# A change to a kernel

A Trainium2 kernel in Tile. Each change is traced through the code before it is run; then its result is given, and at the end why.

## The inputs

The reference program's inputs, by name, type and shape:

~~~text
x: float32 [8, 512, 256]
ctx_1024: float32 [8, 512, 256]
mask_1x1xSxS2_ik0: int32 [1, 1, 512, 512]
g_xattn: float32 [1]
g_ffn: float32 [1]
L0_xattn_wq: float32 [256, 256]
L0_xattn_bq: float32 [256]
L0_xattn_wk: float32 [256, 256]
L0_xattn_bk: float32 [256]
L0_xattn_wv: float32 [256, 256]
L0_xattn_bv: float32 [256]
L0_xattn_wo: float32 [256, 256]
L0_xattn_bo: float32 [256]
L0_ffn_router_w: float32 [256, 8]
L0_ffn_router_b: float32 [8]
L0_ffn_expert_up: float32 [8, 1024, 256]
L0_ffn_expert_down: float32 [8, 256, 1024]
~~~

## The kernel

This version passes the check below.

~~~python
from collections import deque
from contextlib import ExitStack
import concourse.bass as bass
import concourse.tile as tile
from concourse import mybir
from concourse.masks import make_identity
from concourse._compat import with_exitstack
F32 = mybir.dt.float32
I32 = mybir.dt.int32
U32 = mybir.dt.uint32
AF = mybir.ActivationFunctionType
ALU = mybir.AluOpType
AX = mybir.AxisListType
PSUM = bass.MemoryType.PSUM
P = 128
B, S, D = 8, 512, 256
H, DH = 16, 16
E, FF = 8, 1024
DC = D // P
QT = S // P
FC = FF // P
EPS = 1e-5
NEG = -1e9
RSQRT_MAGIC = 1597463007.0
@with_exitstack
def flamingo_layer(ctx: ExitStack, tc: tile.TileContext, a: dict, out: bass.AP):
    nc = tc.nc
    const = ctx.enter_context(tc.tile_pool(name="const", bufs=1))
    keep = ctx.enter_context(tc.tile_pool(name="keep", bufs=1))
    wpool = ctx.enter_context(tc.tile_pool(name="experts", bufs=2))
    def fixed(shape, name, dtype=F32):
        return const.tile(shape, dtype, tag=name, name=name)
    xs = [keep.tile([P, QT, D], F32, tag=f"x{b}", name=f"x{b}") for b in range(B)]
    x2T = [keep.tile([P, DC, S], F32, tag=f"x2T{b}", name=f"x2T{b}") for b in range(B)]
    comb = [keep.tile([P, QT, E], F32, tag=f"comb{b}", name=f"comb{b}") for b in range(B)]
    def token_rows(ap, b):
        return ap[b * S : (b + 1) * S, :].rearrange("(t p) d -> p t d", p=P)
    def load_x(b):
        nc.sync.dma_start(out=xs[b], in_=token_rows(a["x"], b))
    experts = {}
    def load_expert(e):
        up = wpool.tile([P, DC, FF], F32, tag="up", name=f"up{e}")
        down = wpool.tile([P, FC, D], F32, tag="down", name=f"down{e}")
        nc.sync.dma_start(out=up, in_=a["upT"][e].rearrange("(c p) f -> p c f", p=P))
        nc.sync.dma_start(out=down, in_=a["downT"][e].rearrange("(c p) d -> p c d", p=P))
        experts[e] = (up, down)
    load_x(0)
    w = {}
    for n in ("wqT", "wkT", "wvT", "woT"):
        w[n] = fixed([P, DC, D], n)
    bq = fixed([P, DC], "bq")
    bk = fixed([P, DC], "bk")
    bv = fixed([P, D], "bv")
    bo = fixed([P, D], "bo")
    rw = fixed([P, DC, E], "rw")
    rb = fixed([P, E], "rb")
    gates = fixed([P, 2], "gates")
    tg = fixed([P, 2], "tg")
    def load_w(n):
        nc.sync.dma_start(out=w[n], in_=a[n].rearrange("(c p) d -> p c d", p=P))
    nc.gpsimd.dma_start(out=bq, in_=a["bq"])
    nc.gpsimd.dma_start(out=bk, in_=a["bk"])
    nc.gpsimd.dma_start(out=bv, in_=a["bv"].partition_broadcast(P))
    nc.gpsimd.dma_start(out=bo, in_=a["bo"].partition_broadcast(P))
    nc.gpsimd.dma_start(out=rb, in_=a["rb"].partition_broadcast(P))
    nc.gpsimd.dma_start(out=gates[:, 0:1], in_=a["g_xattn"].partition_broadcast(P))
    nc.gpsimd.dma_start(out=gates[:, 1:2], in_=a["g_ffn"].partition_broadcast(P))
    nc.gpsimd.dma_start(out=rw, in_=a["rw"].rearrange("(c p) e -> p c e", p=P))
    ident = fixed([P, P], "ident")
    make_identity(nc, ident)
    ones = fixed([P, P], "ones")
    nc.gpsimd.memset(ones, 1.0)
    iota_i = fixed([P, E], "iota_i", I32)
    nc.gpsimd.iota(iota_i, pattern=[[1, E]], base=0, channel_multiplier=0)
    iota = fixed([P, E], "iota")
    nc.vector.tensor_copy(iota, iota_i)
    nc.scalar.activation(tg, gates, AF.Tanh)
    half = fixed([P, 2], "half")
    ident_v = ident.rearrange("p (g r i) -> p g r i", r=2, i=DH)
    for r in range(2):
        nc.vector.tensor_reduce(half[:, r : r + 1], ident_v[:, :, r, :], AX.XY, ALU.add)
    nc.vector.tensor_scalar(half, half, 1.0 / DH**0.5, None, ALU.mult)
    negm = fixed([P, QT, S], "negm")
    qscale = fixed([P, 2, S], "qscale")
    with ExitStack() as att:
        pool = lambda name, bufs, **kw: att.enter_context(tc.tile_pool(name=name, bufs=bufs, **kw))
        p2 = pool("att2", 2)
        p4 = pool("att4", 3)
        small = pool("small", 4)
        ps_s = pool("ps_s", 3, space=PSUM)
        ps_g = pool("ps_g", 3, space=PSUM)
        ps_av = pool("ps_av", 2, space=PSUM)
        def bank(name):
            return ps_g.tile([P, 512], F32, tag="g", name=name)
        ctxs = {}
        def load_ctx(b):
            t = p2.tile([P, DC, S], F32, tag="ctxT", name=f"ctxT{b}")
            nc.sync.dma_start(out=t, in_=a["ctxT"][b].rearrange("(c p) s -> p c s", p=P))
            ctxs[b] = t
        load_w("wkT")
        load_ctx(0)
        load_w("wqT")
        mask_i = p2.tile([P, QT, S], I32, tag="q", name="mask_i")
        nc.sync.dma_start(out=mask_i, in_=a["mask"].rearrange("(t p) k -> p t k", p=P))
        load_w("wvT")
        load_w("woT")
        nc.vector.tensor_scalar(negm, mask_i, 0.0, NEG, ALU.is_equal, ALU.mult)
        some = fixed([P, QT], "some")
        nc.vector.tensor_reduce(some, negm, AX.X, ALU.max)
        nc.vector.tensor_scalar(some, some, NEG / 2, None, ALU.is_gt)
        some_ps = bank("some_ps")
        for t in range(QT):
            diag = small.tile([P, P], F32, tag="diag", name=f"diag{t}")
            nc.vector.tensor_scalar(diag, ident, some[:, t : t + 1], None, ALU.mult)
            nc.tensor.matmul(some_ps[:, t * P : (t + 1) * P], lhsT=ones, rhs=diag, start=True, stop=True)
        for r in range(2):
            nc.vector.tensor_scalar(qscale[:, r, :], some_ps, half[:, r : r + 1], None, ALU.mult)
        def layernorm_scale(b, which):
            nm = f"{which}_{b}"
            mv = small.tile([P, QT, 2], F32, tag="mv", name=f"mv_{nm}")
            for t in range(QT):
                st = small.tile([P, 6], F32, tag="st", name=f"st_{nm}_{t}")
                nc.vector.bn_stats(st, xs[b][:, t, :])
                nc.vector.bn_aggr(mv[:, t, :], st)
            v = small.tile([P, QT], F32, tag="var", name=f"var_{nm}")
            nc.vector.tensor_scalar(v, mv[:, :, 1], EPS, None, ALU.add)
            y = small.tile([P, QT], F32, tag="rstd", name=f"rstd_{nm}")
            nc.vector.tensor_scalar(y.bitcast(I32), v.bitcast(I32), -0.5, RSQRT_MAGIC, ALU.mult, ALU.add)
            for i in range(3):
                yy = small.tile([P, QT], F32, tag="yy", name=f"yy_{nm}_{i}")
                nc.vector.tensor_tensor(yy, y, y, ALU.mult)
                hv = small.tile([P, QT], F32, tag="hv", name=f"hv_{nm}_{i}")
                nc.vector.scalar_tensor_tensor(hv, yy, -0.5, v, ALU.mult, ALU.mult)
                y2 = small.tile([P, QT], F32, tag="rstd", name=f"rstd_{nm}_{i}")
                nc.vector.scalar_tensor_tensor(y2, hv, 1.5, y, ALU.add, ALU.mult)
                y = y2
            return mv, y
        def normalized_T(b, which, dst):
            said = {}
            def stats():
                said["mv"], said["rstd"] = layernorm_scale(b, which)
                said["xn"] = p2.tile([P, QT, D], F32, tag="xn", name=f"xn_{which}_{b}")
            def scale(t):
                nc.vector.tensor_scalar(
                    said["xn"][:, t, :], xs[b][:, t, :],
                    said["mv"][:, t, 0:1], said["rstd"][:, t : t + 1], ALU.subtract, ALU.mult,
                )
            def turn(c):
                ps = bank(f"xnT_ps_{which}_{b}_{c}")
                for t in range(QT):
                    nc.tensor.transpose(ps[:, t * P : (t + 1) * P], said["xn"][:, t, c * P : (c + 1) * P], ident)
                nc.scalar.copy(dst[:, c, :], ps)
            return (
                [stats]
                + [lambda t=t: scale(t) for t in range(QT)]
                + [lambda c=c: turn(c) for c in range(DC)]
            )
        qkv = {}
        def prepare(b):
            xnT = p2.tile([P, DC, S], F32, tag="xnT", name=f"xnT{b}")
            kT = p2.tile([P, DC, S], F32, tag="kT", name=f"kT{b}")
            q = p2.tile([P, 2, DC, S], F32, tag="q", name=f"q{b}")
            v = p2.tile([P, QT, D], F32, tag="v", name=f"v{b}")
            qkv[b] = (q, kT, v)
            ctxT = ctxs[b]
            def project(wt, src, c, name):
                ps = bank(f"{name}_ps_{b}_{c}")
                for dc in range(DC):
                    nc.tensor.matmul(
                        ps, lhsT=w[wt][:, dc, c * P : (c + 1) * P], rhs=src[:, dc, :],
                        start=(dc == 0), stop=(dc == DC - 1),
                    )
                return ps
            def keys(c):
                ps = project("wkT", ctxT, c, "k")
                nc.scalar.activation(kT[:, c, :], ps, AF.Identity, bias=bk[:, c : c + 1])
            def queries(c):
                ps = project("wqT", xnT, c, "q")
                for r in range(2):
                    nc.vector.scalar_tensor_tensor(
                        q[:, r, c, :], ps, bq[:, c : c + 1], qscale[:, r, :], ALU.add, ALU.mult
                    )
            def values(t):
                ps = bank(f"v_ps_{b}_{t}")
                for dc in range(DC):
                    nc.tensor.matmul(
                        ps[:, :D], lhsT=ctxT[:, dc, t * P : (t + 1) * P], rhs=w["wvT"][:, dc, :],
                        start=(dc == 0), stop=(dc == DC - 1),
                    )
                nc.vector.tensor_tensor(v[:, t, :], ps[:, :D], bv, ALU.add)
            return (
                [lambda c=c: keys(c) for c in range(DC)]
                + normalized_T(b, "a", xnT)
                + [lambda c=c: queries(c) for c in range(DC)]
                + [lambda t=t: values(t) for t in range(QT)]
            )
        def over_e(ap):
            return ap.unsqueeze(2).to_broadcast([P, QT, E])
        def over_t(ap):
            return ap.unsqueeze(1).to_broadcast([P, QT, E])
        def finish(b):
            def route():
                def t3(name, dtype=F32):
                    return small.tile([P, QT, E], dtype, tag=name, name=f"{name}{b}", bufs=2)
                def t2(name):
                    return small.tile([P, QT], F32, tag=name, name=f"{name}{b}", bufs=2)
                ps = bank(f"route_ps{b}")
                for t in range(QT):
                    for dc in range(DC):
                        nc.tensor.matmul(
                            ps[:, t * E : (t + 1) * E], lhsT=x2T[b][:, dc, t * P : (t + 1) * P], rhs=rw[:, dc, :],
                            start=(dc == 0), stop=(dc == DC - 1),
                        )
                lg = t3("lg")
                nc.vector.tensor_tensor(
                    lg, ps[:, : QT * E].rearrange("p (t e) -> p t e", e=E), over_t(rb), ALU.add
                )
                mx = t2("mx")
                nc.vector.tensor_reduce(mx, lg, AX.X, ALU.max)
                nc.vector.tensor_tensor(lg, lg, over_e(mx), ALU.subtract)
                pr = t3("pr")
                nc.scalar.activation(pr, lg, AF.Exp)
                sm = t2("sm")
                nc.vector.tensor_reduce(sm, pr, AX.X, ALU.add)
                rs = t2("rs")
                nc.vector.reciprocal(rs, sm)
                nc.vector.tensor_tensor(pr, pr, over_e(rs), ALU.mult)
                top = t3("top")
                idx = t3("idx", U32)
                for t in range(QT):
                    nc.vector.max(top[:, t, :], pr[:, t, :])
                    nc.vector.max_index(idx[:, t, :], top[:, t, :], pr[:, t, :])
                ix = t3("ix")
                nc.vector.tensor_copy(ix, idx)
                parts = []
                for i in range(2):
                    c = t3(f"pick{i}")
                    nc.vector.tensor_tensor(c, over_t(iota), over_e(ix[:, :, i]), ALU.is_equal)
                    nc.vector.tensor_tensor(c, c, over_e(top[:, :, i]), ALU.mult)
                    parts.append(c)
                nc.vector.tensor_tensor(comb[b], parts[0], parts[1], ALU.add)
                nc.vector.tensor_scalar(comb[b], comb[b], tg[:, 1:2], None, ALU.mult)
            return normalized_T(b, "f", x2T[b]) + [route]
        def scores(b, t, h, rowsum):
            q, kT, _ = qkv[b]
            c, j, r = h // 8, (h % 8) // 2, h % 2
            lo = 32 * j
            ps = ps_s.tile([P, S], F32, tag="s", name=f"s_{b}_{t}_{h}")
            nc.tensor.matmul(
                ps, lhsT=q[lo : lo + 32, r, c, t * P : (t + 1) * P], rhs=kT[lo : lo + 32, c, :],
                start=True, stop=True,
            )
            pe = p4.tile([P, S], F32, tag="pe", name=f"pe_{b}_{t}_{h}", bufs=5)
            nmax = small.tile([P, 1], F32, tag="nmax", name=f"nmax_{b}_{t}_{h}", bufs=6)
            nc.vector.tensor_tensor_reduce(
                pe, ps, negm[:, t, :], scale=-1.0, scalar=3.0e38, op0=ALU.add, op1=ALU.min, accum_out=nmax
            )
            nc.scalar.activation(pe, pe, AF.Exp, bias=nmax, scale=-1.0, accum_out=rowsum[:, h : h + 1])
            return pe
        def weigh(b, t, h, pe, av, on_scalar):
            _, _, v = qkv[b]
            ps = bank(f"pT_ps_{b}_{t}_{h}")
            for k in range(QT):
                nc.tensor.transpose(ps[:, k * P : (k + 1) * P], pe[:, k * P : (k + 1) * P], ident)
            pT = p4.tile([P, S], F32, tag="pT", name=f"pT_{b}_{t}_{h}")
            if on_scalar:
                nc.scalar.copy(pT, ps)
            else:
                nc.vector.tensor_copy(pT, ps)
            for k in range(QT):
                nc.tensor.matmul(
                    av[:, h * DH : (h + 1) * DH], lhsT=pT[:, k * P : (k + 1) * P],
                    rhs=v[:, k, h * DH : (h + 1) * DH], start=(k == 0), stop=(k == QT - 1),
                )
        def project_out(b, t, av, rowsum):
            said = {}
            def norm():
                rinv = small.tile([P, H], F32, tag="rinv", name=f"rinv_{b}_{t}")
                nc.vector.reciprocal(rinv, rowsum)
                o = p2.tile([P, H, DH], F32, tag="o", name=f"o_{b}_{t}")
                nc.vector.tensor_tensor(
                    o, av.rearrange("p (h d) -> p h d", d=DH), rinv.unsqueeze(2).to_broadcast([P, H, DH]), ALU.mult
                )
                said["o"] = o.rearrange("p h d -> p (h d)")
            def turn():
                ps = bank(f"oT_ps_{b}_{t}")
                for c in range(DC):
                    nc.tensor.transpose(ps[:, c * P : (c + 1) * P], said["o"][:, c * P : (c + 1) * P], ident)
                oT = p2.tile([P, DC, P], F32, tag="oT", name=f"oT_{b}_{t}")
                nc.scalar.copy(oT.rearrange("p c q -> p (c q)"), ps[:, :D])
                said["oT"] = oT
            def add():
                ps = bank(f"proj_ps_{b}_{t}")
                for c in range(DC):
                    nc.tensor.matmul(
                        ps[:, :D], lhsT=said["oT"][:, c, :], rhs=w["woT"][:, c, :],
                        start=(c == 0), stop=(c == DC - 1),
                    )
                y = p2.tile([P, D], F32, tag="y", name=f"y_{b}_{t}")
                nc.vector.tensor_tensor(y, ps[:, :D], bo, ALU.add)
                nc.vector.scalar_tensor_tensor(
                    xs[b][:, t, :], y, tg[:, 0:1], xs[b][:, t, :], ALU.mult, ALU.add
                )
            return [norm, turn, add]
        ORDER = [8 * c + 2 * j + r for c in range(2) for r in range(2) for j in range(4)]
        BEHIND = 2
        waiting = deque()
        steps = deque()
        def second_stage():
            args, last = waiting.popleft()
            weigh(*args)
            if last is not None:
                soon.extend(project_out(*last))
        soon = deque()
        for step in prepare(0):
            step()
        n = 0
        for b in range(B):
            if b + 1 < B:
                load_x(b + 1)
                load_ctx(b + 1)
            if b == 1:
                load_expert(0)
                load_expert(1)
            later = deque(prepare(b + 1)) if b + 1 < B else deque()
            for t in range(QT):
                rowsum = small.tile([P, H], F32, tag="rowsum", name=f"rowsum_{b}_{t}")
                av = ps_av.tile([P, D], F32, tag="av", name=f"av_{b}_{t}")
                for i, h in enumerate(ORDER):
                    pe = scores(b, t, h, rowsum)
                    last = (b, t, av, rowsum) if i == H - 1 else None
                    waiting.append(((b, t, h, pe, av, n % 2 == 0), last))
                    n += 1
                    if len(waiting) > BEHIND:
                        second_stage()
                    if soon:
                        soon.popleft()()
                        if not soon and t == 0 and b > 0:
                            steps.extend(finish(b - 1))
                    elif steps and n % 2:
                        steps.popleft()()
                    elif later and t > 0 and n % 2:
                        later.popleft()()
            while steps:
                steps.popleft()()
            while later:
                later.popleft()()
        while waiting:
            second_stage()
        while soon:
            soon.popleft()()
        for step in finish(B - 1):
            step()
    with tc.tile_pool(name="hT", bufs=2) as hpool, tc.tile_pool(
        name="ps_h", bufs=4, space=PSUM
    ) as ps_h, tc.tile_pool(name="ps_o", bufs=4, space=PSUM) as ps_o:
        def go_up(e, b):
            up = experts[e][0]
            hT = hpool.tile([P, FC, S], F32, tag="hT", name=f"hT_{e}_{b}")
            for f in range(FC):
                ps = ps_h.tile([P, S], F32, tag="h", name=f"h_ps_{e}_{b}_{f}")
                for dc in range(DC):
                    nc.tensor.matmul(
                        ps, lhsT=up[:, dc, f * P : (f + 1) * P], rhs=x2T[b][:, dc, :],
                        start=(dc == 0), stop=(dc == DC - 1),
                    )
                nc.scalar.activation(hT[:, f, :], ps, AF.Gelu)
            return hT
        def go_down(e, b, hT):
            down = experts[e][1]
            for t in range(QT):
                ps = ps_o.tile([P, D], F32, tag="o", name=f"o_ps_{e}_{b}_{t}")
                for f in range(FC):
                    nc.tensor.matmul(
                        ps, lhsT=hT[:, f, t * P : (t + 1) * P], rhs=down[:, f, :],
                        start=(f == 0), stop=(f == FC - 1),
                    )
                nc.vector.scalar_tensor_tensor(
                    xs[b][:, t, :], ps, comb[b][:, t, e : e + 1], xs[b][:, t, :], ALU.mult, ALU.add
                )
            if e == E - 1:
                nc.sync.dma_start(out=token_rows(out, b), in_=xs[b])
        behind = None
        for e in range(E):
            for b in range(B):
                hT = go_up(e, b)
                if behind is not None:
                    go_down(*behind)
                    if b == 0 and 0 < e < E - 1:
                        load_expert(e + 1)
                behind = (e, b, hT)
        go_down(*behind)
def kernel(**inputs):
    import numpy as np
    import concourse.bacc as bacc
    from concourse.bass_utils import run_bass_kernel_spmd
    def flat(name, *shape):
        return np.ascontiguousarray(inputs[name]).reshape(*shape)
    def turned(name, *axes):
        return np.ascontiguousarray(np.asarray(inputs[name]).transpose(*axes))
    given = {
        "x": flat("x", B * S, D),
        "ctxT": turned("ctx_1024", 0, 2, 1),
        "mask": flat("mask_1x1xSxS2_ik0", S, S),
        "g_xattn": flat("g_xattn", 1),
        "g_ffn": flat("g_ffn", 1),
        "wqT": turned("L0_xattn_wq", 1, 0),
        "wkT": turned("L0_xattn_wk", 1, 0),
        "wvT": turned("L0_xattn_wv", 1, 0),
        "woT": turned("L0_xattn_wo", 1, 0),
        "bq": np.ascontiguousarray(flat("L0_xattn_bq", DC, P).T),
        "bk": np.ascontiguousarray(flat("L0_xattn_bk", DC, P).T),
        "bv": flat("L0_xattn_bv", D),
        "bo": flat("L0_xattn_bo", D),
        "rw": flat("L0_ffn_router_w", D, E),
        "rb": flat("L0_ffn_router_b", E),
        "upT": turned("L0_ffn_expert_up", 0, 2, 1),
        "downT": turned("L0_ffn_expert_down", 0, 2, 1),
    }
    nc = bacc.Bacc("TRN2", target_bir_lowering=False, num_devices=1)
    arrays, args = {}, {}
    for name, v in given.items():
        arrays[f"in_{name}"] = v
        args[name] = nc.dram_tensor(f"in_{name}", v.shape, mybir.dt.from_np(v.dtype), kind="ExternalInput").ap()
    out = nc.dram_tensor("out_0", (B * S, D), F32, kind="ExternalOutput").ap()
    with tile.TileContext(nc) as tc:
        flamingo_layer(tc, args, out)
    r = run_bass_kernel_spmd(nc, [arrays], core_ids=[0])
    return r.results[0]["out_0"].reshape(B, S, D)
~~~

## The check

Each version is built for the chip and then run in the instruction-level simulator with its race detector on. The run must end, and the outputs must be finite and agree with the reference within bounds. A version can fail by a data race, a semaphore race, a deadlock, NaN or inf, wrong values, a read of memory that it has not written, or a refusal by the build. The simulator fills memory that was never written with NaN and refuses most reads of bytes that still belong to an earlier tile. Tile gives a tile its slot at its first write; tiles of one tag take their slots in the order in which the code first writes them, while other ready work may be reordered; a deadlock over slots is found when the kernel is built. The race detector takes semaphore waits and drains, with what follows from them, as order. Queue order serves between TensorE's matmuls and transposes, except in the row-tile case below; on another engine it does not order a compute instruction's write after an earlier compute instruction's read, whatever the distance. It also counts as data races, when nothing orders them, two engines on one PSUM bank and 32-partition quadrant, reads included; two matmuls from different row tiles of one tiling mode into one bank and quadrant; and two Pool instructions in which different Q7 cores both read or both write the same 16 partitions, the cores being counted from each operand's start partition. A wait on an engine's compute instruction covers its earlier compute instructions. Most reads of SBUF or PSUM bytes last written under another tensor's name are refused, padding included.

## Change 1, to the kernel above

~~~diff
--- before.py
+++ after.py
@@ -27,7 +27,7 @@
     nc = tc.nc
     const = ctx.enter_context(tc.tile_pool(name="const", bufs=1))
     keep = ctx.enter_context(tc.tile_pool(name="keep", bufs=1))
-    wpool = ctx.enter_context(tc.tile_pool(name="experts", bufs=2))
+    first = ctx.enter_context(tc.tile_pool(name="expert0", bufs=1))
     def fixed(shape, name, dtype=F32):
         return const.tile(shape, dtype, tag=name, name=name)
     xs = [keep.tile([P, QT, D], F32, tag=f"x{b}", name=f"x{b}") for b in range(B)]
@@ -38,9 +38,9 @@
     def load_x(b):
         nc.sync.dma_start(out=xs[b], in_=token_rows(a["x"], b))
     experts = {}
-    def load_expert(e):
-        up = wpool.tile([P, DC, FF], F32, tag="up", name=f"up{e}")
-        down = wpool.tile([P, FC, D], F32, tag="down", name=f"down{e}")
+    def load_expert(e, pool):
+        up = pool.tile([P, DC, FF], F32, tag="up", name=f"up{e}")
+        down = pool.tile([P, FC, D], F32, tag="down", name=f"down{e}")
         nc.sync.dma_start(out=up, in_=a["upT"][e].rearrange("(c p) f -> p c f", p=P))
         nc.sync.dma_start(out=down, in_=a["downT"][e].rearrange("(c p) d -> p c d", p=P))
         experts[e] = (up, down)
@@ -87,6 +87,7 @@
         p2 = pool("att2", 2)
         p4 = pool("att4", 3)
         small = pool("small", 4)
+        vpool = pool("values", 1)
         ps_s = pool("ps_s", 3, space=PSUM)
         ps_g = pool("ps_g", 3, space=PSUM)
         ps_av = pool("ps_av", 2, space=PSUM)
@@ -97,6 +98,9 @@
             t = p2.tile([P, DC, S], F32, tag="ctxT", name=f"ctxT{b}")
             nc.sync.dma_start(out=t, in_=a["ctxT"][b].rearrange("(c p) s -> p c s", p=P))
             ctxs[b] = t
+        vals = [vpool.tile([P, QT, H, 2 * DH], F32, tag=f"v{i}", name=f"v{i}") for i in range(2)]
+        for t in vals:
+            nc.gpsimd.memset(t[:, :, :, DH:], 1.0)
         load_w("wkT")
         load_ctx(0)
         load_w("wqT")
@@ -139,7 +143,7 @@
             said = {}
             def stats():
                 said["mv"], said["rstd"] = layernorm_scale(b, which)
-                said["xn"] = p2.tile([P, QT, D], F32, tag="xn", name=f"xn_{which}_{b}")
+                said["xn"] = p2.tile([P, QT, D], F32, tag="xn", name=f"xn_{which}_{b}", bufs=1)
             def scale(t):
                 nc.vector.tensor_scalar(
                     said["xn"][:, t, :], xs[b][:, t, :],
@@ -157,10 +161,10 @@
             )
         qkv = {}
         def prepare(b):
-            xnT = p2.tile([P, DC, S], F32, tag="xnT", name=f"xnT{b}")
+            xnT = p2.tile([P, DC, S], F32, tag="xnT", name=f"xnT{b}", bufs=1)
             kT = p2.tile([P, DC, S], F32, tag="kT", name=f"kT{b}")
             q = p2.tile([P, 2, DC, S], F32, tag="q", name=f"q{b}")
-            v = p2.tile([P, QT, D], F32, tag="v", name=f"v{b}")
+            v = vals[b % 2]
             qkv[b] = (q, kT, v)
             ctxT = ctxs[b]
             def project(wt, src, c, name):
@@ -187,7 +191,10 @@
                         ps[:, :D], lhsT=ctxT[:, dc, t * P : (t + 1) * P], rhs=w["wvT"][:, dc, :],
                         start=(dc == 0), stop=(dc == DC - 1),
                     )
-                nc.vector.tensor_tensor(v[:, t, :], ps[:, :D], bv, ALU.add)
+                nc.vector.tensor_tensor(
+                    v[:, t, :, :DH], ps[:, :D].rearrange("p (h d) -> p h d", d=DH),
+                    bv.rearrange("p (h d) -> p h d", d=DH), ALU.add,
+                )
             return (
                 [lambda c=c: keys(c) for c in range(DC)]
                 + normalized_T(b, "a", xnT)
@@ -241,51 +248,61 @@
                 nc.vector.tensor_tensor(comb[b], parts[0], parts[1], ALU.add)
                 nc.vector.tensor_scalar(comb[b], comb[b], tg[:, 1:2], None, ALU.mult)
             return normalized_T(b, "f", x2T[b]) + [route]
-        def scores(b, t, h, rowsum):
+        def scores(b, h, t):
             q, kT, _ = qkv[b]
             c, j, r = h // 8, (h % 8) // 2, h % 2
             lo = 32 * j
-            ps = ps_s.tile([P, S], F32, tag="s", name=f"s_{b}_{t}_{h}")
+            ps = ps_s.tile([P, S], F32, tag="s", name=f"s_{b}_{h}_{t}")
             nc.tensor.matmul(
                 ps, lhsT=q[lo : lo + 32, r, c, t * P : (t + 1) * P], rhs=kT[lo : lo + 32, c, :],
                 start=True, stop=True,
             )
-            pe = p4.tile([P, S], F32, tag="pe", name=f"pe_{b}_{t}_{h}", bufs=5)
-            nmax = small.tile([P, 1], F32, tag="nmax", name=f"nmax_{b}_{t}_{h}", bufs=6)
+            pe = p4.tile([P, S], F32, tag="pe", name=f"pe_{b}_{h}_{t}", bufs=5)
+            nmax = small.tile([P, 1], F32, tag="nmax", name=f"nmax_{b}_{h}_{t}", bufs=6)
             nc.vector.tensor_tensor_reduce(
                 pe, ps, negm[:, t, :], scale=-1.0, scalar=3.0e38, op0=ALU.add, op1=ALU.min, accum_out=nmax
             )
-            nc.scalar.activation(pe, pe, AF.Exp, bias=nmax, scale=-1.0, accum_out=rowsum[:, h : h + 1])
+            nc.scalar.activation(pe, pe, AF.Exp, bias=nmax, scale=-1.0)
             return pe
-        def weigh(b, t, h, pe, av, on_scalar):
-            _, _, v = qkv[b]
-            ps = bank(f"pT_ps_{b}_{t}_{h}")
+        def turn_weights(b, h, t, pe, pT, on_vector):
+            ps = bank(f"pT_ps_{b}_{h}_{t}")
             for k in range(QT):
                 nc.tensor.transpose(ps[:, k * P : (k + 1) * P], pe[:, k * P : (k + 1) * P], ident)
-            pT = p4.tile([P, S], F32, tag="pT", name=f"pT_{b}_{t}_{h}")
-            if on_scalar:
-                nc.scalar.copy(pT, ps)
+            src = ps.rearrange("p (k q) -> p k q", q=P)
+            dst = pT[:, :, t * P : (t + 1) * P]
+            if on_vector:
+                nc.vector.tensor_copy(dst, src)
             else:
-                nc.vector.tensor_copy(pT, ps)
-            for k in range(QT):
-                nc.tensor.matmul(
-                    av[:, h * DH : (h + 1) * DH], lhsT=pT[:, k * P : (k + 1) * P],
-                    rhs=v[:, k, h * DH : (h + 1) * DH], start=(k == 0), stop=(k == QT - 1),
-                )
-        def project_out(b, t, av, rowsum):
+                nc.scalar.copy(dst, src)
+        def weigh(b, h, k, pT, av):
+            lo = 32 * ((h % 8) // 2)
+            nc.tensor.matmul(
+                av[lo : lo + 32, :], lhsT=qkv[b][2][:, k, h, :], rhs=pT[:, k, :], start=(k == 0), stop=(k == QT - 1)
+            )
+        def divide(b, c, r, av, o):
             said = {}
-            def norm():
-                rinv = small.tile([P, H], F32, tag="rinv", name=f"rinv_{b}_{t}")
-                nc.vector.reciprocal(rinv, rowsum)
-                o = p2.tile([P, H, DH], F32, tag="o", name=f"o_{b}_{t}")
+            def fetch():
+                said["raw"] = p2.tile([P, S], F32, tag="raw", name=f"raw_{b}_{c}_{r}")
+                nc.scalar.copy(said["raw"], av)
+            def turn():
+                ps = bank(f"o_ps_{b}_{c}_{r}")
+                for t in range(QT):
+                    nc.tensor.transpose(ps[:, t * P : (t + 1) * P], said["raw"][:, t * P : (t + 1) * P], ident)
+                parts = ps.rearrange("p (t j i) -> p t j i", t=QT, i=2 * DH)
+                rinv = small.tile([P, QT, 4], F32, tag="rinv", name=f"rinv_{b}_{c}_{r}")
+                nc.vector.reciprocal(rinv, parts[:, :, :, DH])
                 nc.vector.tensor_tensor(
-                    o, av.rearrange("p (h d) -> p h d", d=DH), rinv.unsqueeze(2).to_broadcast([P, H, DH]), ALU.mult
-                )
-                said["o"] = o.rearrange("p h d -> p (h d)")
+                    o.rearrange("p t (c j r) d -> p t c j r d", c=2, r=2)[:, :, c, :, r, :],
+                    parts[:, :, :, :DH], rinv.unsqueeze(3).to_broadcast([P, QT, 4, DH]), ALU.mult,
+                )
+            return [fetch, turn]
+        def project_out(b, t, o):
+            said = {}
             def turn():
+                row = o[:, t].rearrange("p h d -> p (h d)")
                 ps = bank(f"oT_ps_{b}_{t}")
                 for c in range(DC):
-                    nc.tensor.transpose(ps[:, c * P : (c + 1) * P], said["o"][:, c * P : (c + 1) * P], ident)
+                    nc.tensor.transpose(ps[:, c * P : (c + 1) * P], row[:, c * P : (c + 1) * P], ident)
                 oT = p2.tile([P, DC, P], F32, tag="oT", name=f"oT_{b}_{t}")
                 nc.scalar.copy(oT.rearrange("p c q -> p (c q)"), ps[:, :D])
                 said["oT"] = oT
@@ -301,17 +318,37 @@
                 nc.vector.scalar_tensor_tensor(
                     xs[b][:, t, :], y, tg[:, 0:1], xs[b][:, t, :], ALU.mult, ALU.add
                 )
-            return [norm, turn, add]
-        ORDER = [8 * c + 2 * j + r for c in range(2) for r in range(2) for j in range(4)]
+            return [turn, add]
         BEHIND = 2
-        waiting = deque()
-        steps = deque()
-        def second_stage():
-            args, last = waiting.popleft()
-            weigh(*args)
-            if last is not None:
-                soon.extend(project_out(*last))
-        soon = deque()
+        GROUPS = [(c, r) for c in range(2) for r in range(2)]
+        scored, weighing = deque(), deque()
+        soon, steps = deque(), deque()
+        open_tiles = {}
+        def second_stage(n):
+            b, h, t, pe = scored.popleft()
+            if t == 0:
+                open_tiles["pT"] = p2.tile([P, QT, S], F32, tag="pT", name=f"pT_{b}_{h}")
+            pT = open_tiles["pT"]
+            turn_weights(b, h, t, pe, pT, n % 3 == 0)
+            if t == QT - 1:
+                weighing.extend((b, h, k, pT) for k in range(QT))
+        def third_stage():
+            b, h, k, pT = weighing.popleft()
+            if k == 0 and h % 8 < 2:
+                open_tiles["av"] = ps_av.tile([P, S], F32, tag="av", name=f"av_{b}_{h}")
+            av = open_tiles["av"]
+            weigh(b, h, k, pT, av)
+            if k == QT - 1 and h % 8 >= 6:
+                if (h // 8, h % 2) == GROUPS[0]:
+                    open_tiles["o"] = p2.tile([P, QT, H, DH], F32, tag="o", name=f"o{b}", bufs=1)
+                o = open_tiles["o"]
+                soon.extend(divide(b, h // 8, h % 2, av, o))
+                if (h // 8, h % 2) == GROUPS[-1]:
+                    for t in range(QT):
+                        steps.extend(project_out(b, t, o))
+                    steps.extend(finish(b))
+                    if b + 2 < B:
+                        steps.extend(prepare(b + 2))
         for step in prepare(0):
             step()
         n = 0
@@ -319,39 +356,33 @@
             if b + 1 < B:
                 load_x(b + 1)
                 load_ctx(b + 1)
+            if b == 0:
+                steps.extend(prepare(1))
             if b == 1:
-                load_expert(0)
-                load_expert(1)
-            later = deque(prepare(b + 1)) if b + 1 < B else deque()
-            for t in range(QT):
-                rowsum = small.tile([P, H], F32, tag="rowsum", name=f"rowsum_{b}_{t}")
-                av = ps_av.tile([P, D], F32, tag="av", name=f"av_{b}_{t}")
-                for i, h in enumerate(ORDER):
-                    pe = scores(b, t, h, rowsum)
-                    last = (b, t, av, rowsum) if i == H - 1 else None
-                    waiting.append(((b, t, h, pe, av, n % 2 == 0), last))
-                    n += 1
-                    if len(waiting) > BEHIND:
-                        second_stage()
-                    if soon:
-                        soon.popleft()()
-                        if not soon and t == 0 and b > 0:
-                            steps.extend(finish(b - 1))
-                    elif steps and n % 2:
-                        steps.popleft()()
-                    elif later and t > 0 and n % 2:
-                        later.popleft()()
+                load_expert(0, first)
+            for c, r in GROUPS:
+                for h in range(8 * c + r, 8 * c + 8, 2):
+                    for t in range(QT):
+                        scored.append((b, h, t, scores(b, h, t)))
+                        if weighing:
+                            third_stage()
+                        if len(scored) > BEHIND:
+                            second_stage(n)
+                        n += 1
+                        if soon:
+                            soon.popleft()()
+                        elif steps:
+                            steps.popleft()()
             while steps:
                 steps.popleft()()
-            while later:
-                later.popleft()()
-        while waiting:
-            second_stage()
-        while soon:
-            soon.popleft()()
-        for step in finish(B - 1):
-            step()
-    with tc.tile_pool(name="hT", bufs=2) as hpool, tc.tile_pool(
+        while scored:
+            second_stage(n)
+            n += 1
+        while weighing:
+            third_stage()
+        while soon or steps:
+            (soon or steps).popleft()()
+    with tc.tile_pool(name="expert", bufs=2) as rest, tc.tile_pool(name="hT", bufs=2) as hpool, tc.tile_pool(
         name="ps_h", bufs=4, space=PSUM
     ) as ps_h, tc.tile_pool(name="ps_o", bufs=4, space=PSUM) as ps_o:
         def go_up(e, b):
@@ -382,12 +413,12 @@
                 nc.sync.dma_start(out=token_rows(out, b), in_=xs[b])
         behind = None
         for e in range(E):
+            if e + 1 < E:
+                load_expert(e + 1, rest)
             for b in range(B):
                 hT = go_up(e, b)
                 if behind is not None:
                     go_down(*behind)
-                    if b == 0 and 0 < e < E - 1:
-                        load_expert(e + 1)
                 behind = (e, b, hT)
         go_down(*behind)
 def kernel(**inputs):
~~~

### Trace

1. Hunks in the diff's order.
- `wpool` (bufs=2) becomes `first` (bufs=1); `load_expert` takes a pool.
- New pool `values`: `v0`, `v1`, each `[P, QT, H, 2 * DH]`; Pool memsets fill `t[:, :, :, DH:]` with 1.0.
- `xn` and `xnT` drop to bufs=1; `v = vals[b % 2]`; `values` writes `v[:, t, :, :DH]`.
- `scores` loses `accum_out`; the loop is head outside, query tile inside.
- `turn_weights` fills `pT` `[P, QT, S]` (now in `p2`, 2 slots); `weigh` writes `av[lo : lo + 32, :]` of a `[P, S]` bank.
- `divide` is new (`raw`, `rinv` `[P, QT, 4]`, `o` with bufs=1); `project_out` loses `norm`.
- The driver uses `scored`, `weighing`, `soon`, `steps`; `prepare(b + 2)` is queued behind `finish(b)`.
- Experts: 0 in `first`, the others in `rest` (bufs=2), loaded at the top of each `e`.

2. SBUF space, in bytes per partition.
- `keep`: 32768 + 32768 + 1024 = 66560.
- `const`: weights 8192, `negm` 8192, `qscale` 4096, `bv` and `bo` 2048, `ident` and `ones` 1024, `rw` 64, nine small ones at 32 (bq, bk, rb, gates, tg, iota_i, iota, half, some) 288. Sum 23904.
- `first`: 8192 + 8192 = 16384.
- `att2`: ctxT 8192, q 16384, xn 4096, xnT 4096, kT 8192, pT 16384, raw 4096, o 4096, oT 2048, y 2048. Sum 69632.
- `pe` 10240; `small` 5248; `values` 2 x 8192 = 16384.
- Total 208352. The Trainium skill's SBUF page gives about 208 KiB usable, 212992. The same count for the passing code gives 208608, so this version is 256 bytes smaller.
- Expert phase: 106848 + 32768 + 32768 = 172384.
- PSUM: 3 + 3 + 2 = 8 banks, then 4 + 4. Space closes.

3. Values and the ones columns. Is every byte of `v` written before `weigh` reads it? Columns 0..15 of each head come from `nc.vector.tensor_tensor(v[:, t, :, :DH], ...)` for t = 0..3; columns 16..31 come from the memset. Both use the names `v0` and `v1`, which are never reallocated, so the ones persist when batch 2 rewrites `v0`. The memsets touch distinct tiles from partition 0, so each Q7 core keeps to its own partitions. The DVE operands are PSUM, SBUF and an SBUF output of two free dimensions: legal.

4. `weigh` shapes. `lhsT=qkv[b][2][:, k, h, :]` is [128, 32], `rhs=pT[:, k, :]` is [128, 512], the output is [32, 512] at partition 0, 32, 64 or 96, in one bank of 2048 bytes.
- Does one head's `start` destroy another's sum? Heads 0, 2, 4, 6 of a group write quadrants 0..3 of one bank. The Trainium skill's PSUM page has the clear cover the bank only on the quadrants written, so the groups are independent.
- All these matmuls have K = 128, one row tile, so there is no row-tile conflict.
- All 128 partitions are written by the time k = 3 of j = 3 triggers `divide`.

5. Contents. `turn_weights` for t puts (key, k, q) at `pT[:, :, t * P : (t + 1) * P]`; four t values fill it, and only then is `weighing` extended. Output row lo+i is the weighted sum for i < 16 and the row sum for i >= 16. After the transpose, `ps` holds (q, t, j, i) with 4*4*32 = 512. `parts[:, :, :, DH]` is index 16, a row sum. `(c j r)` with c=2, r=2 gives h = 8c + 2j + r, as in `scores`. The values agree, and the removed `rowsum` has no reader left.

6. Is the division's operand legal? Output free dimensions are t (step 256), j (step 32), d (step 1): three. `parts` has steps 128, 32, 1; `rinv` broadcasts d with step 0. The microarchitecture notes in the Trainium skill give this instruction three 3-D patterns, and the partition dimension is counted apart. Only one input is in PSUM. It fits.

7. Pipeline, by trips. Head position p is scored at trips 4p..4p+3, turned two trips later, weighed at 4p+6..4p+9.
- Position 0: `pT` first written at trip 2, weighed at trips 6..9. Position 2's `pT` is first written at trip 10, after the last reader of position 0. Two slots suffice.
- Position 3 ends at trip 21: `fetch` at trip 21, `turn` at 22.
- Position 15 ends at trip 69, which is trip 5 of batch b+1: `fetch` at 5, `turn` at 6, the eight `project_out` steps at 7..14. The next batch's first `o` write is trip 22, so `o` with one slot is read out first.
- `soon` has priority, so `project_out` never precedes the last `turn`.

8. Is `prepare(b + 2)` too early? It is built at trip 5 of batch b+1. `load_x(b + 2)` and `load_ctx(b + 2)` ran at the top of that iteration, so `ctxs[b]` inside it exists. Its writes into `q`, `kT` and `vals[b % 2]` follow the last scores (trip 63) and last weigh (trip 5) of batch b in code. 8 + 8 + 15 = 31 steps fit in the remaining trips, and `while steps` drains the rest before batch b+2 scores. `prepare(1)` has 15 steps in batch 0.

9. `xn` and `xnT` with one slot: `normalized_T` runs stats, four scales, two turns in one unbroken order of `steps`. `xn_f_0`'s first write follows both `turn` reads of `xn_a_1`; `xnT` is read by `queries` before the next preparation. No write needs a slot whose last reader depends on that write.

10. Tail. After trip 63 of batch 7, head 15's t = 2, 3 remain in `scored`, and head 14's k = 2, 3 in `weighing`. The drains turn both, weigh six times, then run `divide`, `project_out` and `finish(7)`. `b + 2 < B` is false for 6 and 7.

11. Experts, the sharpest question: does `load_expert(e + 1, rest)` lock? At e = 2 it writes `up3` and `down3` into the slots of expert 1. `up1` was last read in `go_up(1, 7)`, earlier. `down1` is still read by `go_down(1, 7)`, which the code issues after `go_up(2, 0)`, that is, after the `down3` load.
- Does that reader need `down3`? `down = experts[e][1]` with e = 1 is `down1`; its other inputs are `hT_1_7`, `ps_o`, `comb` and `xs`. `go_up(2, 0)` needs `up2` and the slot of `hT_1_6`, whose reader `go_down(1, 6)` came earlier.
- Only the load waits. Other ready work passes it, and the sync queue holds nothing that `go_down(1, 7)` needs. The release counts all accessors, so `down1` is not overwritten early. There is no cycle; the same holds for e = 3..6, and at e = 1 the second slot is free.

12. PSUM sharing. Each `bank` tile is filled by TensorE and emptied by one engine; `av` is read only by ScalarE after its sixteen matmuls. Tile's dependencies order these pairs, and two live tiles never share a bank.

13. Weighing. No fault was found. The riskiest access is the `down{e+1}` load placed before the last reader of `down{e-1}`; it closes on `behind = (e, b, hT)` with `down = experts[e][1]`, which makes that reader independent of the load. Next comes the 32-partition accumulation, closed by `start=(k == 0)` acting on its own quadrant. The forecast is a pass.

Verdict before the run: it passes the check (chance of passing: 83 in 100).

### Result

The version passed the check.

## Why change 1 passed

A near version deadlocked:

~~~text
DeadlockException: Deadlock detected!
Tile ctxT4_3474 (needed by I-3475, InstDMACopy from kernel.py::99) is waiting for a slot of tag 'ctxT' of pool 'att2' (bufs=2); all of that tag's slots are held by ctxT2_1226, ctxT3_2352.
Tile xn_f_0_1584 (needed by I-1600, InstTensorScalarPtr from kernel.py::148) is waiting for a slot of tag 'xn' of pool 'att2' (bufs=1); all of that tag's slots are held by xn_a_2_1320.
Tile pe_1_5_0_1754 (needed by I-1756, InstCustomDveAnt from kernel.py::262) is waiting for a slot of tag 'pe' of pool 'att4' (bufs=5); all of that tag's slots are held by pe_1_1_3_1631, pe_1_3_0_1646, pe_1_3_1_1665, pe_1_3_2_1684, pe_1_3_3_1738.
[cut]
~~~

From that version to this one (the hunks that bear on the fault; one other is left out):

~~~diff
--- before.py
+++ after.py
@@ -324,18 +324,30 @@
         scored, weighing = deque(), deque()
         soon, steps = deque(), deque()
+        open_tiles = {}
         def second_stage(n):
-            b, h, t, pe, pT, av, o = scored.popleft()
+            b, h, t, pe = scored.popleft()
+            if t == 0:
+                open_tiles["pT"] = p2.tile([P, QT, S], F32, tag="pT", name=f"pT_{b}_{h}")
+            pT = open_tiles["pT"]
             turn_weights(b, h, t, pe, pT, n % 3 == 0)
             if t == QT - 1:
-                weighing.extend((b, h, k, pT, av, o) for k in range(QT))
+                weighing.extend((b, h, k, pT) for k in range(QT))
         def third_stage():
-            b, h, k, pT, av, o = weighing.popleft()
+            b, h, k, pT = weighing.popleft()
+            if k == 0 and h % 8 < 2:
+                open_tiles["av"] = ps_av.tile([P, S], F32, tag="av", name=f"av_{b}_{h}")
+            av = open_tiles["av"]
             weigh(b, h, k, pT, av)
             if k == QT - 1 and h % 8 >= 6:
+                if (h // 8, h % 2) == GROUPS[0]:
+                    open_tiles["o"] = p2.tile([P, QT, H, DH], F32, tag="o", name=f"o{b}", bufs=1)
+                o = open_tiles["o"]
                 soon.extend(divide(b, h // 8, h % 2, av, o))
                 if (h // 8, h % 2) == GROUPS[-1]:
                     for t in range(QT):
-                        soon.extend(project_out(b, t, o))
-                    soon.extend(finish(b))
+                        steps.extend(project_out(b, t, o))
+                    steps.extend(finish(b))
+                    if b + 2 < B:
+                        steps.extend(prepare(b + 2))
         for step in prepare(0):
             step()
@@ -345,15 +357,12 @@
                 load_x(b + 1)
                 load_ctx(b + 1)
-                steps.extend(prepare(b + 1))
+            if b == 0:
+                steps.extend(prepare(1))
             if b == 1:
                 load_expert(0, first)
-            o = p2.tile([P, QT, H, DH], F32, tag="o", name=f"o{b}", bufs=1)
             for c, r in GROUPS:
-                av = ps_av.tile([P, S], F32, tag="av", name=f"av_{b}_{c}_{r}")
-                for j in range(4):
-                    h = 8 * c + 2 * j + r
-                    pT = p2.tile([P, QT, S], F32, tag="pT", name=f"pT_{b}_{h}")
+                for h in range(8 * c + r, 8 * c + 8, 2):
                     for t in range(QT):
-                        scored.append((b, h, t, scores(b, h, t), pT, av, o))
+                        scored.append((b, h, t, scores(b, h, t)))
                         if weighing:
                             third_stage()
~~~

The place likeliest to break is the single-slot tag: `said["xn"] = p2.tile([P, QT, D], F32, tag="xn", name=f"xn_{which}_{b}", bufs=1)`. Two users follow each other, `finish(b)` and the preparation of a later batch.

The rule comes from the check and from step 11: tiles of one tag are first written in code order, and a slot frees only after all accessors of its tile. So one user's scales and turns must all have run before the next user's first write can.

In the near version `steps.extend(prepare(b + 1))` stood at the top of a batch and `finish(b)` went into `soon`, which is popped first. In batch 1, trips 0 to 4 ran two `keys`, `stats` and two scales of `xn_a_2`; from trip 5 `soon` took over. `finish(0)` then wrote `xn_f_0` from trip 16, ahead of the remaining scales and turns of `xn_a_2`. The message names that pair. The cycle likely closes over tag `g`: the banks of those turns come after `xnT_ps_f_0_0`, which needs `xn_f_0`. The oldest held weight, `pe_1_1_3`, is turned at trip 21, just behind that bank at trip 20. The `ctxT4` wait is likely a consequence.

Here `steps.extend(finish(b))` and then `steps.extend(prepare(b + 2))` share one queue, and `soon` holds only `divide`, which never touches `xn`.

On a chip. No chip run of this version is shown, and a pass in the simulator leaves that open.

The trace in hindsight. Step 9 decided it: "one unbroken order of `steps`" is what keeps the one `xn` slot safe, and step 8 gave the order of `finish(b)` and `prepare(b + 2)`.

Step 10 is false: "head 14's k = 2, 3 in `weighing`". Position 14 is head 13, since the last group is 9, 11, 13, 15; the count of six weighs still holds.

The byte totals 208352 and 208608, the 31 steps and the trips in steps 7 and 8 recount correctly.

Step 13 named the `down{e+1}` load as the riskiest access; the near run shows that the order of the `xn` users was fatal. The pass settles the build doubts of steps 2, 6 and 11.

To carry over. When a tag is cut to one slot and its users run from two work queues with priority, check that no queue can start the next user between the first write and the last read of the current one.
